# A change to a kernel

A Trainium2 kernel in raw Bass for eight cores. Each change is traced through the code before it is run; then its result is given, and at the end why.

## The inputs

The reference program's inputs, by name, type and shape, before any split over the cores:

~~~text
x: float32 [2, 512, 1024]
ctx_4096: float32 [2, 1024, 1024]
L0_attn_Wq: float32 [1024, 1024]
L0_attn_Wk: float32 [1024, 1024]
L0_attn_Wv: float32 [1024, 1024]
L0_attn_Wo: float32 [1024, 1024]
L0_xattn_x1_scale: float32 [1]
L0_xattn_x1_zp: float32 [1]
L0_xattn_x2_scale: float32 [1]
L0_xattn_x2_zp: float32 [1]
L0_ffn_gate_w: float32 [2752, 1024]
L0_ffn_up_w: float32 [2752, 1024]
L0_ffn_down_w: float32 [1024, 2752]
L0_ffn_gate_a: float32 [16, 1024]
L0_ffn_gate_b: float32 [2752, 16]
L0_ffn_up_a: float32 [16, 1024]
L0_ffn_up_b: float32 [2752, 16]
L0_ffn_down_a: float32 [16, 2752]
L0_ffn_down_b: float32 [1024, 16]
~~~

## The kernel

This version passes the check below. Parts that the changes do not touch are left out, as marked.

~~~python
import numpy as np
import concourse.bass as bass
from concourse import mybir
F32 = mybir.dt.float32
F32R = mybir.dt.float32r
BF16 = mybir.dt.bfloat16
FP16 = mybir.dt.float16
ALU = mybir.AluOpType
ACT = mybir.ActivationFunctionType
AX = mybir.AxisListType
NCORES = 8
P = 128
BATCH, SEQ, D = 2, 512, 1024
NK = D // P
KC = SEQ // P
NH, HD = 32, 32
HG = P // HD
NG = NH // HG
HALF = 512
HH = HALF // HD
# ... lines 21 to 25 left out
SM_SCALE = np.float32(1.0) / np.sqrt(np.float32(HD))
# ... lines 27 to 29 left out
KCH = 4
NB = (FH + HALF - 1) // HALF
LASTW = FH - (NB - 1) * HALF
DW = D + RANK
DCOL = ((0, 346, 346), (346, 348, 348), (694, 346, 330))
# ... lines 35 to 41 stand in the diff
def _ffn_chunks():
    order, gate, up, down = [], {}, {}, {}
    n = NATT
    for b in range(NB):
        if b < NB - 1:
# ... lines 47 to 60 left out
FFN, GATE, UP, DOWN = _ffn_chunks()
NCH = NATT + len(FFN)
# ... lines 63 to 65 left out
LOW = ["G" if c in (0, 1, O0 + 1, O0 + 2, O0 + 3) else "V" for c in range(NCH)]
RAW_CYCLE = ["e4", "b1", "e0", "e1", "e2", "e3", "b2", "b3", "e5", "e6", "e7", "b4", "b0"]
def raw_slot(c):
    return f"b{c % BASE_RAW}" if c < NATT else RAW_CYCLE[(c - NATT) % len(RAW_CYCLE)]
RAW_USERS = {}
for _c in range(NCH):
    RAW_USERS.setdefault(raw_slot(_c), []).append(_c)
# ... lines 73 to 82 stand in the diff
WARM = (70, 20, 65)
def at_slot(i, lag):
    n = (i - lag) // HG
    return n if (i - lag) % HG == 0 and 0 <= n < NG else None
def scored(i):
    first = i - SCORE_LAG
    return (first, first + 1) if first % 2 == 0 and 0 <= first < NH else ()
def loaded_count(c):
# ... lines 91 to 97 stand in the diff
    return used_count(PROJ.index((kind, h, 1)), t)
def wait(eng, sem, count):
    if count > 0:
        eng.wait_ge(sem, count)
class Memory:
    def __init__(self, nc, start):
        self.nc, self.top = nc, start
    def new(self, name, shape, dt):
        size = int(np.prod(shape[1:])) * (2 if dt in (BF16, FP16) else 4)
        at = self.top
        self.top += -(-size // 32) * 32
        return self.nc.alloc_sbuf_tensor_at(name, shape, dt, offset=at), at
    def over(self, at, name, shape, dt):
        return self.nc.alloc_sbuf_tensor_at(name, shape, dt, offset=at)
def build_program(nc):
# ... lines 113 to 124 left out
    mem = Memory(nc, 1152)
    xT_hi, at_region = mem.new("xT_hi", [P, NK, SEQ], F32R)
    xT_lo, _ = mem.new("xT_lo", [P, NK, SEQ], F32R)
    vp = [None, None]
    vp[0], _ = mem.new("vp0", [P, KC, HH, 3 * HD], BF16)
    k_rot, at_keys = mem.new("k_rot", [P, 2, SEQ], F32)
    kT_hi, _ = mem.new("kT_hi", [P, 2, SEQ], F32R)
    kT_lo, _ = mem.new("kT_lo", [P, 2, SEQ], F32R)
    vp[1], at_v1 = mem.new("vp1", [P, KC, HH, 3 * HD], BF16)
    NCR = 3
    c_raw = [mem.over(at_keys + 4 * D * i, f"c_raw{i}", [P, D], F32) for i in range(NCR)]
    assert at_keys + 4 * D * NCR <= at_v1
    ext_raw = [mem.over(at_region + 4 * SLOT * i, f"ext_raw{i}", [P, SLOT], F32) for i in range(EXT_RAW)]
    ext_lo = [mem.over(at_region + 4 * SLOT * i, f"ext_lo{i}", [P, SLOT], F32R) for i in range(EXT_RAW)]
# ... lines 139 to 151 stand in the diff
    db_raw = mem.over(at_q2 + 16 * HALF, "db_raw", [R3, D], F32)
    db_st = mem.over(at_q2 + 16 * HALF + 4 * D, "db_st", [R3, D], F32R)
    qT_hi, at_qT = mem.new("qT_hi", [P, NG, P], F32R)
    qT_lo, at_qT_lo = mem.new("qT_lo", [P, NG, P], F32R)
    x3T_hi = mem.over(at_qT, "x3T_hi", [P, NK, P], F32R)
    x3T_lo = mem.over(at_qT_lo, "x3T_lo", [P, NK, P], F32R)
    NPT = 3
# ... lines 159 to 165 stand in the diff
    t_st = mem.over(at_pT + 12 * NK * R3, "t_st", [R3, P], F32R)
    assert 12 * NK * R3 + 4 * P <= 4 * NPT * KC * P + 4 * NPROB * SEQ
    rope, at_rope = mem.new("rope", [P, 2, 2, HALF], F32)
    gb_raw = [mem.over(at_rope + 8 * HALF * i, f"gb_raw{i}", [R3, 2, HALF], F32) for i in range(2)]
    xres, _ = mem.new("xres", [P, D], F32)
    attn, at_attn = mem.new("attn", [P, D], F32)
    xn = mem.over(at_attn, "xn", [P, D], F32)
    angles = mem.over(at_attn, "angles", [P, 2, KC, HG, HD], F32)
    sil = mem.over(at_attn, "sil", [P, HALF], F32)
    hid = mem.over(at_attn + 4 * HALF, "hid", [P, HALF], F32)
    aT_hi, at_aT = mem.new("aT_hi", [P, NK, P], F32R)
    aT_lo, at_aT_lo = mem.new("aT_lo", [P, NK, P], F32R)
    NHT = HALF // P
    hT_hi = mem.over(at_aT, "hT_hi", [P, 2, NHT, P], F32R)
    hT_lo = mem.over(at_aT_lo, "hT_lo", [P, 2, NHT, P], F32R)
    colsum, _ = mem.new("colsum", [P, D], F32)
    rope_k, at_rope_k = mem.new("rope_k_sb", [P, 2, SEQ], F32)
    code = mem.over(at_rope_k, "code", [P, D], BF16)
    q1T = mem.over(at_rope_k + 2 * D, "q1T", [P, NK, P], BF16)
    tab, _ = mem.new("tab_sb", [P, P + 2 * HD + 2 * KC * HD], F32)
    ident_b, _ = mem.new("ident_b", [P, P], BF16)
    ones, _ = mem.new("ones", [P, P], BF16)
    t2, _ = mem.new("t2", [P, R3], F32)
    t2_st, _ = mem.new("t2_st", [R3, P], F32R)
    scal, _ = mem.new("scal", [P, 13], F32)
    stats, _ = mem.new("stats", [P, KC + 2, 2, 6], F32)
    mv, _ = mem.new("mv", [P, KC + 2, 2], F32)
    var, _ = mem.new("var", [P, KC + 2], F32)
    dev, _ = mem.new("dev", [P, KC + 2], F32)
    rstd, _ = mem.new("rstd", [P, KC + 2], F32)
    newt, _ = mem.new("newt", [P, KC + 2], F32)
    neg_max, _ = mem.new("neg_max", [P, NH], F32)
    sums, _ = mem.new("sums", [P, NH], F32)
    rinv, _ = mem.new("rinv", [P, NH], F32)
    warm, _ = mem.new("warm", [P, 2], F32)
    eps, _ = mem.new("eps", [P, 1], F32)
    shift, _ = mem.new("shift", [P, KC + 2], F32)
    ident = tab[:, 0:P]
# ... lines 204 to 207 left out
    bank = [nc.alloc_psum_tensor(f"bank{i}", [P, HALF], F32) for i in range(8)]
# ... lines 209 to 218 left out
    def width(c):
        if c < NATT:
            return KCH * HALF
        kind, b, _ = FFN[c - NATT]
        return {"g": KCH * HALF, "u": KCH * HALF, "gu": KCH * 2 * LASTW}.get(kind, 2 * DW)
    def chunk_source(c):
        if c < NATT:
            return watt[c]
        kind, b, i = FFN[c - NATT]
        if kind in "gu" and kind != "gu":
# ... lines 229 to 243 left out
    x_turned, x_hi_made, x_lo_made = sem("x_turned"), sem("x_hi_made"), sem("x_lo_made")
    rope_ab, rope_c = sem("rope_ab"), sem("rope_c")
    angles_made, angles_turned, rope_k_made, keys_made, k_swapped, k_sin, k_cos, k_sum, k_hi, k_lo = (sem(n) for n in (
        "angles_made", "angles_turned", "rope_k_made", "keys_made", "k_swapped", "k_sin", "k_cos", "k_sum", "k_hi", "k_lo"))
    rope_turned, rope_hi, rope_lo = sem("rope_turned"), sem("rope_hi"), sem("rope_lo")
    v1_made, v_rest, v2_made, v3_made = (sem(n) for n in ("v1_made", "v_rest", "v2_made", "v3_made"))
    c_scaled, c_clipped, c_coded = sem("c_scaled"), sem("c_clipped"), sem("c_coded")
    score_done, max_made, exp_done = sem("score_done"), sem("max_made"), sem("exp_done")
    p_turned, p_hi_made, p_lo_made, av_done = (sem(n) for n in ("p_turned", "p_hi_made", "p_lo_made", "av_done"))
    rinv_made, o_summed, o_normed = sem("rinv_made"), sem("o_summed"), sem("o_normed")
    a_turned, a_hi_made, a_lo_made = sem("a_turned"), sem("a_hi_made"), sem("a_lo_made")
# ... lines 255 to 267 left out
    S_BANK = [4, 5]
    O_BANK = 7
    Y_BANK = [2, 3]
    C_BANK = [0, 1]
    D_BANK = [5, 6, 7]
    L_BANK = [5, 6, 0]
# ... lines 274 to 281 stand in the diff
        return 2 * (b % 2) + (b < NB - 1)
    def block_width(b):
        return HALF if b < NB - 1 else LASTW
    block = nc.Block()
    with block:
        @block.sync
        def _(sp):
            def load_chunk(c):
                s = raw_slot(c)
                n = RAW_USERS[s].index(c)
                if n > 0:
                    sp.wait_ge(*chunk_done(RAW_USERS[s][n - 1]))
                elif s[0] == "e":
                    i = int(s[1:])
                    if i <= 3:
                        sp.wait_ge(keys_made, NG)
                    if i in (3, 4):
                        sp.wait_ge(av_done, HH)
                    elif i == 5:
                        sp.wait_ge(score_done, NH)
# ... lines 302 to 309 stand in the diff
                    at = slice(2 * P * (pair % 2), 2 * P * (pair % 2 + 1))
                    for i in range(2):
                        sp.dma_start(raw(c)[:, 8 * P * i:8 * P * (i + 1)].rearrange("p (k c) -> p k c", k=KCH),
                                     watt[K0 + 2 * (pair // 2) + i][:, :, at]).then_inc(raw_loaded[s], 16)
                elif src is not None:
                    sp.dma_start(raw(c)[:, 0:width(c)], src.rearrange("p k c -> p (k c)")).then_inc(raw_loaded[s], 16)
                else:
                    _, b, i = FFN[c - NATT]
                    m = NHT * b + 2 * i
                    sp.dma_start(raw(c)[:, :].rearrange("p (m c) -> p m c", m=2),
                                 wdown[m:m + 2].rearrange("m p c -> p m c")).then_inc(raw_loaded[s], 16)
            def load_context(i):
                wait(sp, c_coded, i - NCR + 1)
                sp.dma_start(c_raw[i % NCR][:, :], ctx_in[i]).then_inc(c_loaded[i % NCR], 16)
            def load_gu_b(b):
                n = block_width(b)
                if b < 2:
                    sp.wait_ge(rope_turned, 2)
                else:
                    sp.wait_ge(gb_lo, b - 1)
                sp.dma_start(gb_raw[b % 2][:, :, 0:n], gu_b[:, :, b * HALF:b * HALF + n]).then_inc(gb_loaded[b % 2], 16)
            for t in range(KC):
                for h in range(2):
                    cols = slice(h * HALF, (h + 1) * HALF)
                    sp.dma_start((xtile[t] if t else xres)[:, cols], x_in[t][:, cols]).then_inc(x_loaded[t][h], 16)
                if t == 1:
                    sp.dma_start(tab[:, :], tab_in).then_inc(tab_loaded, 16)
                    load_chunk(0)
# ... lines 338 to 354 stand in the diff
            after_attention = NATT + RAW_CYCLE.index("e6")
            for c in range(NATT, NCH):
                if c == after_attention:
                    sp.wait_ge(av_done, NH)
                    sp.dma_start(a_raw[:, :, :], gu_a).then_inc(a_loaded, 16)
                if c == NATT + len(RAW_CYCLE):
                    sp.wait_ge(prod_done, 2)
                    sp.dma_start(db_raw[:, :], down_b).then_inc(db_loaded, 16)
                for b in range(2, NB):
                    if c == min(GATE[b] - 8 + len(RAW_CYCLE), NCH - 1):
                        load_gu_b(b)
                load_chunk(c)
            for i, j in enumerate(LAST_BANKS):
                at, _, n = DCOL[j]
                sp.wait_ge(y_done, i + 1)
                sp.dma_start(out[:, at:at + n], xres[:, at:at + n]).then_inc(stored, 16)
            sp.wait_ge(stored, 16 * len(DCOL))
        @block.tensor
        def _(pe):
            def weights_hi(c):
                pe.wait_ge(*high_count(c))
# ... lines 376 to 390 left out
            def project(c, t, parts=(0, 1, 2)):
                kind, h, i = PROJ[c]
                dst = bank[Q_BANK[h] if kind == "q" else t][:, :]
                last = product(c, dst, lambda k: xT_hi[:, KCH * i + k, t * P:(t + 1) * P],
                               lambda k: xT_lo[:, KCH * i + k, t * P:(t + 1) * P], HALF, i == 0, i == 1, parts)
                if 2 in parts:
                    last.then_inc(used, 1)
            def turn_x(t):
                for h in range(2):
                    pe.wait_ge(ln_x[t % 2], 2 * (t // 2) + h + 1)
                    wait(pe, x_lo_made, 2 * (t - 2) + h + 1 if t >= 2 else 0)
                    for k in range(KCH):
                        last = pe.transpose(bank[X_BANK[t % 2][h]][:, k * P:(k + 1) * P],
                                            xtile[t][:, (KCH * h + k) * P:(KCH * h + k + 1) * P], ident)
                    last.then_inc(x_turned, 1)
            def project_keys(g, quarter):
                c = K0 + g // 2
                if quarter == 0:
                    weights_hi(c)
                    if g < 2:
# ... lines 411 to 417 stand in the diff
                n = len(steps) // QUARTERS
                for j in range(n * quarter, n * (quarter + 1)):
                    w, x, k = steps[j]
                    if j == 2 * NK:
                        weights_lo(c)
                    last = pe.matmul(bank[g % 2][:, :], w[:, k, P * (g % 2):P * (g % 2 + 1)], x[:, k, :],
                                     start=(j == 0), stop=(j == len(steps) - 1))
                if quarter == QUARTERS - 1:
                    last.then_inc(keys_made, 1)
            def turn_angles():
                pe.wait_ge(angles_made, 2)
                for i in range(2):
                    for t in range(KC):
                        last = pe.transpose(bank[5 + i][:, t * P:(t + 1) * P],
                                            angles[:, i, t, :, :].rearrange("p j d -> p (j d)"), ident)
                    last.then_inc(angles_turned, 1)
            def turn_rope(h):
                pe.wait_ge(rope_ab, h + 1)
                pe.wait_ge(rope_c, h + 1)
                for g in range(HALF // P):
                    last = pe.transpose(bank[Q_BANK[h]][:, g * P:(g + 1) * P],
                                        rope[:, h, 0, g * P:(g + 1) * P], ident)
                last.then_inc(rope_turned, 1)
            def score(pair):
                g = pair[0] // HG
                if pair[0] % HH == 0:
                    pe.wait_ge(rope_lo, pair[0] // HH + 1)
                wait(pe, exp_done, pair[0])
                pe.wait_ge(k_lo, g + 1)
                for n, (q, k) in enumerate(((qT_hi, kT_hi), (qT_hi, kT_lo), (qT_lo, kT_hi))):
                    for i in pair:
                        rows = slice(HD * (i % HG), HD * (i % HG + 1))
                        last = pe.matmul(bank[S_BANK[i % 2]][:, :], q[rows, g, :], k[rows, g % 2, :],
                                         start=(n == 0), stop=(n == 2))
                        if n == 2:
                            last.then_inc(score_done, 1)
            def turn_prob(i):
                pe.wait_ge(exp_done, i + 1)
# ... lines 456 to 462 stand in the diff
                last.then_inc(p_turned, 1)
            def attend(i):
                if i == 0:
                    pe.wait_ge(v3_made, 2 * KC)
# ... lines 467 to 469 left out
                if i % HG == 0:
                    wait(pe, o_summed, i // HG)
                dst = bank[O_BANK][:, 3 * HD * (i % HG):3 * HD * (i % HG + 1)]
                for c in range(KC):
                    high = (pT_hi, 3 * HD)
                    low = (pT_lo, 2 * HD)
                    for part, n in ((high, low) if c == 0 else (low, high)):
                        last = pe.matmul(dst[:, 0:n], part[:, i % NPT, c * P:(c + 1) * P], vp[i // HH][:, c, i % HH, 0:n],
                                         start=(c == 0 and n == 3 * HD), stop=(c == KC - 1 and n == 3 * HD))
# ... lines 479 to 487 stand in the diff
                    pe.wait_ge(v_rest, 2 * KC)
                for h in range(2):
                    c, k = O0 + 2 * (g // KCH) + h, g % KCH
                    if k == 0:
                        weights_hi(c)
                        weights_lo(c)
                    hi, lo = weights(c, HALF)
                    for part, (a, w) in enumerate(((aT_hi, hi), (aT_lo, hi), (aT_hi, lo))):
                        last = pe.matmul(bank[Y_BANK[h]][:, :], a[:, g, :], w[:, k, :], start=(g == 0 and part == 0),
                                         stop=(g == NG - 1 and part == 2))
# ... lines 498 to 517 left out
            for pair in ((0, 1), (2, 3)):
                for c in range(2):
                    for t in pair:
                        pe.wait_ge(x_hi_made, 2 * t + PROJ[c][2] + 1)
                        weights_hi(c)
                        project(c, t, (0,))
                        pe.wait_ge(x_lo_made, 2 * t + PROJ[c][2] + 1)
                        project(c, t, (1,))
                for c in range(2):
                    for t in pair:
# ... lines 528 to 551 stand in the diff
                if scored(i):
                    score(scored(i))
                if 0 <= i - TURN_LAG < NH:
                    turn_prob(i - TURN_LAG)
                if 0 <= i - AV_LAG < NH:
                    attend(i - AV_LAG)
                if i in (NH + 6, NH + 7):
                    add_residual(i - NH - 6)
                if i == OUT_SLOT[-2] + 1:
                    pe.wait_ge(c_coded, NK)
                    pe.wait_ge(exp_done, NH)
                    column_sums(0, 0)
                if i in OUT_SLOT:
                    output_product(OUT_SLOT.index(i))
# ... lines 566 to 625 left out
            def turn_hidden(b):
                pe.wait_ge(hid_made, b + 1)
                wait(pe, h_lo_made, b)
# ... lines 629 to 633 left out
            def turn_t2():
                pe.wait_ge(t2_made, 1)
                pe.transpose(bank[H_BANK][0:R3, 0:P], t2[:, :], ident).then_inc(t2_turned, 1)
            def lora_term(j):
                at, _, n = DCOL[j]
                pe.matmul(bank[L_BANK[j]][:, 0:n], t2_st[:, :], db_st[:, at:at + n],
                          start=(j == 2), stop=True).then_inc(lora_done, 1)
            def down(b, between=None):
                tiles = -(-block_width(b) // P)
                for first in range(0, tiles, 2):
                    c = DOWN[b] + first // 2
                    pair = range(first, min(first + 2, tiles))
# ... lines 646 to 649 left out
                    for i, (n, m, j) in enumerate(steps):
# ... lines 651 to 661 left out
                        at, cols, _ = DCOL[j]
# ... lines 663 to 685 left out
        def _(act):
            def split_high(c):
                s = raw_slot(c)
                act.wait_ge(raw_loaded[s], loaded_count(c))
                if c >= NW:
                    act.wait_ge(*chunk_done(c - NW))
                nc.scalar.activation(w_hi[:, c % NW, 0:width(c)], raw(c)[:, 0:width(c)], ACT.Copy).then_inc(w_hi_made, 1)
# ... lines 693 to 710 left out
            def x_high(t):
                for h in range(2):
                    act.wait_ge(x_turned, 2 * t + h + 1)
                    nc.scalar.activation(xT_hi[:, KCH * h:KCH * (h + 1), t * P:(t + 1) * P],
                                         bank[X_BANK[t % 2][h]][:, :].rearrange("p (k t) -> p k t", k=KCH),
                                         ACT.Copy).then_inc(x_hi_made, 1)
            def rope_high(h):
                act.wait_ge(rope_turned, h + 1)
                nc.scalar.activation(qT_hi[:, KCH * h:KCH * (h + 1), :],
                                     bank[Q_BANK[h]][:, :].rearrange("p (g t) -> p g t", g=KCH),
                                     ACT.Copy).then_inc(rope_hi, 1)
            def keys_high(g):
                act.wait_ge(k_sum, g + 1)
                wait(act, score_done, HG * (g - 1))
                nc.scalar.activation(kT_hi[:, g % 2, :], bank[g % 2][:, :], ACT.Copy).then_inc(k_hi, 1)
            def value_first(v):
                h, t = v // KC, v % KC
                act.wait_ge(used, project_count("v", h, t))
                nc.scalar.activation(vp[h][:, t, :, 0:HD],
                                     bank[t][:, :].rearrange("p (h d) -> p h d", d=HD), ACT.Copy).then_inc(v1_made, 1)
# ... lines 731 to 734 left out
            def exponent(i):
                act.wait_ge(max_made, i + 1)
                wait(act, p_turned, i - NPROB + 1)
                nc.scalar.activation(prob[:, i % NPROB, :], bank[S_BANK[i % 2]][:, :], ACT.Exp, bias=neg_max[:, i:i + 1],
                                     accum_out=sums[:, i:i + 1]).then_inc(exp_done, 1)
            def prob_high(i):
                act.wait_ge(p_turned, i + 1)
                wait(act, av_done, i - NPT + 1)
                nc.scalar.activation(pT_hi[:, i % NPT, :], bank[p_bank(i)][:, :], ACT.Copy,
# ... lines 744 to 750 stand in the diff
            root(1, 0, 2)
            normalise(1)
            x_high(0)
            x_high(1)
            split_high(1)
            root(2, 2, 2)
            normalise(3)
            act.wait_ge(tab_loaded, 16)
            nc.scalar.activation(ident_b[:, :], ident, ACT.Copy)
            x_high(2)
            x_high(3)
# ... lines 762 to 791 stand in the diff
                    attn_high(at_slot(i, NORM_LAG))
                if 0 <= i - TURN_LAG < NH:
                    prob_high(i - TURN_LAG)
                for n in scored(i):
                    exponent(n)
                if at_slot(i, QUARTERS) is not None:
                    keys_high(at_slot(i, QUARTERS))
# ... lines 799 to 805 stand in the diff
            root(3, KC)
            for j in range(2, 4):
                split_quarter(NATT + 2, j)
            for h in range(2):
                act.wait_ge(col_done, h + 1)
                nc.scalar.activation(colsum[:, h * HALF:(h + 1) * HALF], bank[S_BANK[h]][:, :], ACT.Copy).then_inc(col_made, 1)
            act.wait_ge(code_affine, 1)
            cols = slice(HALF, D)
            nc.scalar.activation(xn[:, cols], bank[Y_BANK[1]][:, :], ACT.Identity, scale=CSC, bias=CBI).then_inc(code_scaled, 1)
            act.wait_ge(code_turned, 1)
            nc.scalar.activation(q1T[:, 0:KCH, :], bank[6][:, :].bitcast(BF16)[:, 0:HALF].rearrange("p (k t) -> p k t", k=KCH),
                                 ACT.Copy).then_inc(q1_out[0], 1)
            act.wait_ge(a_loaded, 16)
            nc.scalar.activation(a_hi[:, :, :], a_raw[:, :, :], ACT.Copy).then_inc(ga_hi, 1)
            split_high(NATT + 3)
            def lora_high(b):
# ... lines 822 to 827 left out
                nc.scalar.activation(gb_st[b % 2][:, :, 0:n], gb_raw[b % 2][:, :, 0:n], ACT.Copy).then_inc(gb_hi, 1)
            root(4, KC + 1)
            nc.scalar.activation(warm[:, 0:1], warm[:, 1:2], ACT.Silu)
            for h in range(2):
                act.wait_ge(x3_turned, h + 1)
                nc.scalar.activation(x3T_hi[:, KCH * h:KCH * (h + 1), :],
                                     bank[4 + h][:, :].rearrange("p (k t) -> p k t", k=KCH), ACT.Copy).then_inc(x3_hi_made, 1)
# ... lines 835 to 837 left out
            nc.scalar.activation(t_st[:, :], bank[6][0:R3, 0:P], ACT.Copy).then_inc(t_hi, 1)
            lora_high(1)
            def silu(b):
                act.wait_ge(used, used_count(GATE[b] + 1))
                wait(act, hid_made, b)
# ... lines 843 to 854 left out
            for c in range(NATT + NW, NCH + NW):
# ... lines 856 to 864 left out
                if c == GATE[2] + NW:
                    act.wait_ge(db_loaded, 16)
                    nc.scalar.activation(db_st[:, :], db_raw[:, :], ACT.Copy).then_inc(db_hi, 1)
# ... lines 868 to 870 left out
            nc.scalar.activation(t2[:, :].rearrange("p (c r) -> p c r", c=3)[:, :, 0:RANK],
                                 bank[D_BANK[2]][:, cols - RANK:cols].unsqueeze(1).broadcast_to([P, 3, RANK]),
                                 ACT.Copy).then_inc(t2_made, 1)
            act.wait_ge(t2_turned, 1)
            nc.scalar.activation(t2_st[:, :], bank[H_BANK][0:R3, 0:P], ACT.Copy).then_inc(t2_hi, 1)
        @block.gpsimd
        def _(pool):
            def split_low(c):
                if LOW[c] == "G":
                    pool.wait_ge(*high_count(c))
                    n = width(c)
                    nc.gpsimd.tensor_tensor(low(c)[:, 0:n], raw(c)[:, 0:n], w_hi[:, c % NW, 0:n].bitcast(F32),
                                            ALU.subtract).then_inc(low_made["G"], 1)
# ... lines 884 to 886 left out
            def keys_sine(g):
                pool.wait_ge(k_swapped, g + 1)
                if g == 0:
                    pool.wait_ge(rope_k_made, 2)
                nc.gpsimd.tensor_tensor(k_rot[:, g % 2, :], k_rot[:, g % 2, :], rope_k[:, 1, :], ALU.mult).then_inc(k_sin, 1)
            def value_third(v):
                h, t = v // KC, v % KC
                pool.wait_ge(v2_made, v + 1)
                nc.gpsimd.tensor_tensor(vp[h][:, t, :, 2 * HD:3 * HD],
                                        rope[:, v % 4 // 2, v % 2, :].rearrange("p (h d) -> p h d", d=HD),
# ... lines 897 to 905 stand in the diff
                if g in (2, 4, 6):
                    pool.wait_ge(o_normed, g - 1)
                    split_low(O0 + g // 2)
        @block.vector
        def _(dve):
# ... lines 911 to 915 left out
            def split_low(c):
                if LOW[c] == "V":
                    dve.wait_ge(*high_count(c))
                    n = width(c)
                    nc.vector.tensor_tensor(low(c)[:, 0:n], raw(c)[:, 0:n], w_hi[:, c % NW, 0:n].bitcast(F32),
                                            ALU.subtract).then_inc(low_made["V"], 1)
            def norm_stats(n, src, h):
                return nc.vector.bn_stats(stats[:, n, h, :], src[:, h * HALF:(h + 1) * HALF])
            def norm_root(k, n, m=1):
                at = slice(n, n + m)
# ... lines 926 to 936 left out
                else:
                    link(nc.vector.tensor_tensor(newt[:, at], rstd[:, at], rstd[:, at], ALU.mult))
                    link(nc.vector.tensor_tensor(newt[:, at], newt[:, at], var[:, at], ALU.mult))
                link(nc.vector.tensor_scalar(newt[:, at], newt[:, at], -0.5, 1.5, ALU.mult, ALU.add))
            def norm_scale(n, m=1):
                return nc.vector.tensor_tensor(rstd[:, n:n + m], rstd[:, n:n + m], newt[:, n:n + m], ALU.mult)
            def normalise(n, dst, src):
                for h in range(2):
                    cols = slice(h * HALF, (h + 1) * HALF)
                    nc.vector.tensor_scalar(dst[:, cols], src[:, cols], mv[:, n, 0:1], rstd[:, n:n + 1],
                                            ALU.subtract, ALU.mult).then_inc(ln_x[0], 1)
            def x_low(t):
                for h in range(2):
                    dve.wait_ge(x_hi_made, 2 * t + h + 1)
                    dst = (slice(None), slice(KCH * h, KCH * (h + 1)), slice(t * P, (t + 1) * P))
                    nc.vector.tensor_tensor(xT_lo[dst], bank[X_BANK[t % 2][h]][:, :].rearrange("p (k t) -> p k t", k=KCH),
# ... lines 953 to 960 stand in the diff
                nc.vector.tensor_tensor(a, src, cos_q.unsqueeze(1).broadcast_to([P, HH, HD]), ALU.mult)
                half = HD // 2
                for to, frm in ((0, half), (half, 0)):
                    last = nc.vector.tensor_tensor(b[:, :, to:to + half], src[:, :, frm:frm + half],
                                                   sin_q[:, to:to + half].unsqueeze(1).broadcast_to([P, HH, half]), ALU.mult)
                last.then_inc(rope_ab, 1)
            def rope_low(h):
                dve.wait_ge(rope_hi, h + 1)
                at = slice(KCH * h, KCH * (h + 1))
                nc.vector.tensor_tensor(qT_lo[:, at, :], bank[Q_BANK[h]][:, :].rearrange("p (g t) -> p g t", g=KCH),
                                        qT_hi[:, at, :].bitcast(F32), ALU.subtract).then_inc(rope_lo, 1)
            def keys_swap(g):
                dve.wait_ge(keys_made, g + 1)
                if g == 0:
                    dve.wait_ge(rope_k_made, 2)
                nc.vector.stream_shuffle(k_rot[:, g % 2, :], bank[g % 2][:, :], swap).then_inc(k_swapped, 1)
                dve.wait_ge(k_swapped, g + 1)
                nc.vector.tensor_tensor(bank[g % 2][:, :], bank[g % 2][:, :], rope_k[:, 0, :], ALU.mult).then_inc(k_cos, 1)
# ... lines 979 to 982 left out
            def keys_low(g):
                dve.wait_ge(k_hi, g + 1)
                nc.vector.tensor_tensor(kT_lo[:, g % 2, :], bank[g % 2][:, :], kT_hi[:, g % 2, :].bitcast(F32),
                                        ALU.subtract).then_inc(k_lo, 1)
            def value_parts(v):
                h, t = v // KC, v % KC
# ... lines 989 to 994 stand in the diff
                nc.vector.tensor_copy(vp[h][:, t, :, HD:2 * HD], rest).then_inc(v2_made, 1)
            def context_codes(i):
                dve.wait_ge(c_scaled, i + 1)
                nc.vector.tensor_scalar(c_raw[i % NCR][:, :], c_raw[i % NCR][:, :], 0.0, QMAX, ALU.max, ALU.min).then_inc(c_clipped, 1)
# ... lines 999 to 1001 left out
            def maximum(i):
                dve.wait_ge(score_done, i + 1)
                nc.vector.tensor_reduce(neg_max[:, i:i + 1], bank[S_BANK[i % 2]][:, :], AX.X, ALU.max,
                                        negate=True).then_inc(max_made, 1)
# ... lines 1006 to 1009 left out
            def attn_sums(g):
                dve.wait_ge(av_done, HG * (g + 1))
                nc.vector.tensor_reduce(attn[:, g * P:(g + 1) * P].rearrange("p (j d) -> p j d", d=HD),
                                        bank[O_BANK][:, 0:3 * P].rearrange("p (j c d) -> p j d c", c=3, d=HD),
                                        AX.X, ALU.add).then_inc(o_summed, 1)
            def attn_norm(g):
                heads = slice(HG * g, HG * (g + 1))
                dve.wait_ge(o_summed, g + 1)
                dve.wait_ge(rinv_made, g + 1)
                dst = attn[:, g * P:(g + 1) * P].rearrange("p (j d) -> p j d", d=HD)
                nc.vector.scalar_tensor_tensor(out=dst, in0=dst, scalar=1.0 / P_SCALE,
                                               in1=rinv[:, heads].unsqueeze(2).broadcast_to([P, HG, HD]),
                                               op0=ALU.mult, op1=ALU.mult).then_inc(o_normed, 1)
            def attention_slot(i):
                group = at_slot(i, SUM_LAG)
                if at_slot(i, NORM_LAG) is not None:
                    attn_low(at_slot(i, NORM_LAG))
                if at_slot(i, QUARTERS) is not None:
                    keys_swap(at_slot(i, QUARTERS))
                if group is not None:
# ... lines 1030 to 1039 stand in the diff
                    attn_norm(group)
                if at_slot(i, QUARTERS) is not None:
# ... lines 1042 to 1048 stand in the diff
            nc.vector.memset(eps[:, :], EPS).then_inc(eps_made, 1)
            nc.vector.memset(t2[:, :], 0.0)
            def load_stats(t):
                for h in range(2):
                    dve.wait_ge(x_loaded[t][h], 16)
                    last = norm_stats(t, xtile[t] if t else xres, h)
                link(last)
            def tile_scales(t):
# ... lines 1057 to 1059 left out
                normalise(t, xtile[t], xtile[t] if t else xres)
# ... lines 1061 to 1070 left out
            split_low(0)
# ... lines 1072 to 1074 left out
            nc.vector.reciprocal(R1, S1)
            nc.vector.tensor_tensor(S12, S1, S2, ALU.mult)
            nc.vector.tensor_scalar(D1, Z1, -1.0, QMID, ALU.mult, ALU.add)
            link(nc.vector.tensor_scalar(D2, Z2, -1.0, QMID, ALU.mult, ALU.add))
            nc.vector.tensor_tensor(S12D1, S12, D1, ALU.mult)
# ... lines 1080 to 1118 stand in the diff
            for h in range(2):
                dve.wait_ge(used, used_count(O0 + 2 + h))
                ins = nc.vector.bn_stats(stats[:, n2, h, :], bank[Y_BANK[h]][:, :])
            link(ins)
            norm_root(3, n2)
# ... lines 1124 to 1127 left out
            for h in range(2):
                cols = slice(h * HALF, (h + 1) * HALF)
# ... lines 1130 to 1186 left out
            def hidden(b):
                dve.wait_ge(sil_made, b + 1)
                dve.wait_ge(used, used_count(UP[b] + 1))
                wait(dve, h_turned, b)
                n = block_width(b)
                at = 0 if b < NB - 1 else n
                nc.vector.tensor_tensor(hid[:, 0:n], sil[:, 0:n], bank[up_bank(b)][:, at:at + n], ALU.mult).then_inc(hid_made, 1)
# ... lines 1194 to 1219 left out
            at, _, n = DCOL[2]
            nc.vector.tensor_tensor(xres[:, at:at + n], xres[:, at:at + n], bank[D_BANK[2]][:, 0:n], ALU.add).then_inc(y_added, 1)
# ... lines 1222 to 1224 left out
            for i, j in enumerate(LAST_BANKS):
                at, _, n = DCOL[j]
                dve.wait_ge(lora_done, i + 1)
                nc.vector.tensor_tensor(xres[:, at:at + n], xres[:, at:at + n], bank[L_BANK[j]][:, 0:n], ALU.add).then_inc(y_done, 1)
# ... lines 1229 to 1262 left out
    for core in range(NCORES):
# ... lines 1264 to 1267 left out
        maps.append(dict(o, x=np.ascontiguousarray(a["x"][b].reshape(KC, P, D)[order]),
                         ctx=np.ascontiguousarray(a["ctx_4096"][b].reshape(NK, P, D)),
                         tab=np.ascontiguousarray(np.concatenate(tab, 1))))
# ... lines 1271 to 1279 left out
~~~

## The check

Each version is built for the chip and then run in the instruction-level simulator with its race detector on. The run must end, and the outputs must be finite and agree with the reference within bounds. A version can fail by a data race, a semaphore race, a deadlock, NaN or inf, wrong values, a read of memory that it has not written, or a refusal by the build. The simulator fills memory that was never written with NaN and refuses most reads of bytes that still belong to an earlier tile.

## Change 1, to the kernel above

~~~diff
--- before.py
+++ after.py
@@ -35,7 +35,7 @@
 LAST_BANKS = (2, 0, 1)
 TURN_T2, FIRST_LORA = 9, 3
 SLOT = 2 * DW
-PROJ = [(kind, h, i) for kind in "vqk" for h in range(2) for i in range(2)]
+PROJ = [(kind, h, i) for kind, h in (("v", 0), ("q", 0), ("v", 1), ("q", 1), ("k", 0), ("k", 1)) for i in range(2)]
 K0 = 8
 O0 = len(PROJ)
 NATT = O0 + 4
@@ -73,10 +73,10 @@
 def low_count(c):
     return sum(e == LOW[c] for e in LOW[:c + 1])
 QUARTERS = 4
-SCORE_LAG, TURN_LAG, AV_LAG = 6, 8, 9
-SUM_LAG, NORM_LAG = 13, 14
-HIGH_SLOT = ((O0 + 1, 8), (O0 + 2, 16), (O0 + 3, 24), (NATT, 32), (NATT + 1, 37))
-OUT_SLOT = [17, 21, 25, 29, 33, 37, 40, 44]
+SCORE_LAG, TURN_LAG, AV_LAG = 7, 9, 10
+SUM_LAG, NORM_LAG = 14, 15
+HIGH_SLOT = ((O0 + 1, 8), (O0 + 2, 16), (O0 + 3, 24), (NATT, 34), (NATT + 1, 39))
+OUT_SLOT = [18, 22, 26, 30, 33, 37, 41, 45]
 TWO_BANKS = 26
 KEY_SLOTS = QUARTERS * NG
 NSLOT = OUT_SLOT[-1] + 1
@@ -91,7 +91,7 @@
     users = RAW_USERS[raw_slot(c)]
     return sum(32 if K0 <= n < O0 else 16 for n in users[:users.index(c) + 1])
 UNITS = [(0, 0), (0, 1), (1, 0), (1, 1), (0, 2), (0, 3), (1, 2), (1, 3)]
-UNITS += [(c, t) for c in range(2, NCH) if not K0 <= c < O0 for t in range(KC if c < 4 else 1)]
+UNITS += [(c, t) for c in range(2, NCH) if not K0 <= c < O0 for t in range(KC if c in (4, 5) else 1)]
 def used_count(c, t=None):
     return max(i for i, unit in enumerate(UNITS) if unit[0] == c and t in (None, unit[1])) + 1
 def project_count(kind, h, t):
@@ -139,13 +139,11 @@
     assert at_region + 4 * SLOT * 3 <= at_region + 8 * NK * SEQ <= at_region + 4 * SLOT * 4
     assert at_region + 4 * SLOT * 5 <= at_keys and at_region + 4 * SLOT * 6 <= at_v1
     assert at_region + 4 * SLOT * EXT_RAW <= mem.top
-    base_raw, base_lo, at_base = [], [], []
+    base_raw, base_lo = [], []
     for i in range(BASE_RAW):
         one, at = mem.new(f"base_raw{i}", [P, SLOT], F32)
         base_raw.append(one)
         base_lo.append(mem.over(at, f"base_lo{i}", [P, SLOT], F32R))
-        at_base.append(at)
-    xtile = [mem.over(at_base[(4, 4, 3, 3)[t]] + 4 * D * (t % 2), f"xtile{t}", [P, D], F32) for t in range(KC)]
     w_hi, _ = mem.new("w_hi", [P, NW, SLOT], F32R)
     q2, at_q2 = mem.new("q2", [P, NK, D], BF16)
     gb_st = [mem.over(at_q2 + 8 * HALF * i, f"gb_st{i}", [R3, 2, HALF], F32R) for i in range(2)]
@@ -159,7 +157,9 @@
     pT_hi, at_pT = mem.new("pT_hi", [P, NPT, KC * P], FP16)
     pT_lo, _ = mem.new("pT_lo", [P, NPT, KC * P], FP16)
     NPROB = 3
-    prob, _ = mem.new("prob", [P, NPROB, SEQ], F32)
+    prob, at_prob = mem.new("prob", [P, NPROB, SEQ], F32)
+    xtile = [mem.over(at_v1 + 4 * D * t if t < 3 else at_prob, f"xtile{t}", [P, D], F32) for t in range(KC)]
+    assert 4 * D * 3 <= 2 * KC * HH * 3 * HD and 4 * D <= 4 * NPROB * SEQ
     a_raw = mem.over(at_pT, "a_raw", [P, NK, R3], F32)
     a_hi = mem.over(at_pT + 4 * NK * R3, "a_hi", [P, NK, R3], F32R)
     a_lo = mem.over(at_pT + 8 * NK * R3, "a_lo", [P, NK, R3], F32R)
@@ -274,8 +274,7 @@
     H_BANK = 4
     def p_bank(i):
         return 0 if i >= TWO_BANKS and i % 2 == TWO_BANKS % 2 else 6
-    def a_bank(g):
-        return g % 2 if g < NG - 3 else 1
+    a_cols = slice(3 * P, 4 * P)
     def gate_bank(b):
         return 2 * (b % 2)
     def up_bank(b):
@@ -302,8 +301,6 @@
                         sp.wait_ge(av_done, HH)
                     elif i > 5:
                         sp.wait_ge(av_done, NH)
-                elif c in (3, 4):
-                    sp.wait_ge(x_turned, 2 * KC)
                 src = chunk_source(c)
                 if K0 <= c < O0:
                     pair = c - K0
@@ -338,17 +335,17 @@
                     load_chunk(1)
             load_chunk(2)
             sp.dma_start(scal[:, 0:4], quant_in.partition_broadcast(P)).then_inc(quant_loaded, 16)
+            load_chunk(3)
             for i in range(NCR):
                 load_context(i)
-            load_chunk(3)
             load_chunk(4)
             for i in range(NCR, 2 * NCR):
                 load_context(i)
-            load_chunk(5)
-            load_chunk(6)
+            for c in range(5, 9):
+                load_chunk(c)
             for i in range(2 * NCR, NK):
                 load_context(i)
-            for c in range(7, NATT):
+            for c in range(9, NATT):
                 load_chunk(c)
             load_gu_b(0)
             load_gu_b(1)
@@ -411,7 +408,6 @@
                         pe.wait_ge(v_rest, KC + g + 1)
                     else:
                         pe.wait_ge(k_lo, g - 1)
-                    wait(pe, a_lo_made, g - HG + 1)
                 hi, lo = (w.rearrange("p (k c) -> p k c", k=NK)
                           for w in (w_hi[:, c % NW, 0:KCH * HALF], low(c)[:, 0:KCH * HALF]))
                 steps = [(w, x, k) for w, x in ((hi, xT_hi), (hi, xT_lo), (lo, xT_hi)) for k in range(NK)]
@@ -456,7 +452,6 @@
                 wait(pe, p_lo_made, i if i < TWO_BANKS else i - 1)
                 if i == TWO_BANKS:
                     pe.wait_ge(k_lo, NG - 1)
-                    pe.wait_ge(a_lo_made, NG - 3)
                 for c in range(KC):
                     last = pe.transpose(bank[p_bank(i)][:, c * P:(c + 1) * P],
                                         prob[:, i % NPROB, c * P:(c + 1) * P], ident)
@@ -479,9 +474,8 @@
                 last.then_inc(av_done, 1)
             def turn_attn(g):
                 pe.wait_ge(o_normed, g + 1)
-                pe.wait_ge(k_lo, min(g + 3, NG))
-                wait(pe, a_lo_made, g if g > NG - 3 else 0)
-                pe.transpose(bank[a_bank(g)][:, 0:P], attn[:, g * P:(g + 1) * P], ident).then_inc(a_turned, 1)
+                wait(pe, a_lo_made, g)
+                pe.transpose(bank[O_BANK][:, a_cols], attn[:, g * P:(g + 1) * P], ident).then_inc(a_turned, 1)
             def output_product(g):
                 pe.wait_ge(a_lo_made, g + 1)
                 if g == 0:
@@ -528,24 +522,24 @@
                         project(c, t, (2,))
                     if pair[0] == 0:
                         turn_x(2 + c)
-            for c in range(2, 4):
-                if c == 3:
+            for c in range(2, K0):
+                weights_hi(c)
+                if PROJ[c][0] == "q":
+                    project(c, 0)
+                    continue
+                for t in range(KC):
+                    if c == 4:
+                        pe.wait_ge(v_rest, t + 1)
+                    project(c, t, (0, 1) if c == 4 else (0, 1, 2))
+                for t in range(KC if c == 4 else 0):
+                    project(c, t, (2,))
+                if c == 4:
+                    turn_rope(0)
                     turn_angles()
-                weights_hi(c)
-                for t in range(KC):
-                    if c == 2:
-                        pe.wait_ge(v_rest, t + 1)
-                    project(c, t, (0, 1) if c == 2 else (0, 1, 2))
-                for t in range(KC if c == 2 else 0):
-                    project(c, t, (2,))
-            for c in range(4, K0):
-                weights_hi(c)
-                project(c, 0)
-            turn_rope(0)
             for i in range(NSLOT):
                 if i < KEY_SLOTS:
                     project_keys(i // QUARTERS, i % QUARTERS)
-                if i == 2:
+                if i == 3:
                     turn_rope(1)
                 if at_slot(i, NORM_LAG) is not None:
                     turn_attn(at_slot(i, NORM_LAG))
@@ -744,7 +738,7 @@
                                      scale=P_SCALE).then_inc(p_hi_made, 1)
             def attn_high(g):
                 act.wait_ge(a_turned, g + 1)
-                nc.scalar.activation(aT_hi[:, g, :], bank[a_bank(g)][:, 0:P], ACT.Copy).then_inc(a_hi_made, 1)
+                nc.scalar.activation(aT_hi[:, g, :], bank[O_BANK][:, a_cols], ACT.Copy).then_inc(a_hi_made, 1)
             act.wait_ge(const_made, 1)
             act.wait_ge(eps_made, 1)
             nc.scalar.activation(warm[:, 0:1], warm[:, 1:2], ACT.Sqrt)
@@ -762,30 +756,31 @@
             nc.scalar.activation(warm[:, 0:1], warm[:, 1:2], ACT.Exp)
             split_high(2)
             split_high(3)
+            for v in range(2):
+                value_first(v)
             act.wait_ge(scal_made, 1)
             for i in range(NCR):
                 context_affine(i)
-            for v in range(KC):
+            for v in range(2, KC):
                 value_first(v)
             split_high(4)
+            split_high(5)
             for i in range(NCR, 2 * NCR):
                 context_affine(i)
-            split_high(5)
             split_high(6)
+            split_high(7)
+            split_high(8)
+            rope_high(0)
+            for i in range(2):
+                act.wait_ge(angles_turned, i + 1)
+                nc.scalar.activation(rope_k[:, i, :], bank[5 + i][:, :], ACT.Copy).then_inc(rope_k_made, 1)
+            split_high(9)
             for v in range(KC, 2 * KC):
                 value_first(v)
             for i in range(2 * NCR, NK):
                 context_affine(i)
-            for i in range(2):
-                act.wait_ge(angles_turned, i + 1)
-                nc.scalar.activation(rope_k[:, i, :], bank[5 + i][:, :], ACT.Copy).then_inc(rope_k_made, 1)
-            split_high(7)
-            split_high(8)
-            split_high(9)
-            split_high(10)
-            rope_high(0)
-            split_high(11)
-            split_high(12)
+            for c in range(10, 13):
+                split_high(c)
             rope_high(1)
             for i in range(NSLOT):
                 if at_slot(i, NORM_LAG) is not None:
@@ -799,7 +794,7 @@
                 for c, first in HIGH_SLOT:
                     if first <= i < first + 4:
                         split_quarter(c, i - first)
-                if i == NH + 8:
+                if i == NH + 9:
                     nc.scalar.activation(warm[:, 0:1], warm[:, 1:2], ACT.Sqrt)
             for j in range(2):
                 split_quarter(NATT + 2, j)
@@ -897,9 +892,9 @@
                                         vp[h][:, t, :, HD:2 * HD], ALU.subtract).then_inc(v3_made, 1)
             for c in range(2):
                 split_low(c)
-            for v in range(2 * KC):
-                value_third(v)
             for h in range(2):
+                for v in range(KC * h, KC * (h + 1)):
+                    value_third(v)
                 rope_sum(h)
             for g in range(NG):
                 keys_sine(g)
@@ -953,8 +948,7 @@
                                             xT_hi[dst].bitcast(F32), ALU.subtract).then_inc(x_lo_made, 1)
             def rope_products(h):
                 dve.wait_ge(used, project_count("q", h, 0))
-                if h == 0:
-                    dve.wait_ge(v3_made, 2 * KC)
+                dve.wait_ge(v3_made, KC * (h + 1))
                 src = bank[Q_BANK[h]][:, :].rearrange("p (h d) -> p h d", d=HD)
                 a = rope[:, h, 0, :].rearrange("p (h d) -> p h d", d=HD)
                 b = rope[:, h, 1, :].rearrange("p (h d) -> p h d", d=HD)
@@ -989,6 +983,8 @@
                 rest = rope[:, v % 4 // 2, v % 2, :].rearrange("p (h d) -> p h d", d=HD)
                 dve.wait_ge(v1_made, v + 1)
                 wait(dve, v3_made, v - 3)
+                if v == KC:
+                    dve.wait_ge(rope_turned, 1)
                 nc.vector.tensor_tensor(rest, bank[t][:, :].rearrange("p (h d) -> p h d", d=HD), vp[h][:, t, :, 0:HD],
                                         ALU.subtract).then_inc(v_rest, 1)
                 dve.wait_ge(v_rest, v + 1)
@@ -1030,10 +1026,10 @@
                     heads = slice(HG * group, HG * (group + 1))
                     nc.vector.reciprocal(rinv[:, heads], sums[:, heads]).then_inc(rinv_made, 1)
                     attn_sums(group)
+                for n in scored(i):
+                    maximum(n)
                 if at_slot(i, QUARTERS + 1) is not None:
                     keys_low(at_slot(i, QUARTERS + 1))
-                for n in scored(i):
-                    maximum(n)
                 if 0 <= i - TURN_LAG < NH:
                     prob_low(i - TURN_LAG)
                 if group is not None:
@@ -1042,7 +1038,7 @@
                     keys_sum(at_slot(i, QUARTERS))
             def attn_low(g):
                 dve.wait_ge(a_hi_made, g + 1)
-                nc.vector.tensor_tensor(aT_lo[:, g, :], bank[a_bank(g)][:, 0:P], aT_hi[:, g, :].bitcast(F32),
+                nc.vector.tensor_tensor(aT_lo[:, g, :], bank[O_BANK][:, a_cols], aT_hi[:, g, :].bitcast(F32),
                                         ALU.subtract).then_inc(a_lo_made, 1)
             nc.vector.memset(warm[:, :], 1.0)
             nc.vector.memset(ones[:, :], 1.0).then_inc(const_made, 1)
@@ -1080,39 +1076,40 @@
             link(nc.vector.tensor_tensor(KDD, D1, D2, ALU.mult))
             link(nc.vector.tensor_scalar(KDD, KDD, float(D), None, ALU.mult))
             nc.vector.reciprocal(R2, S2).then_inc(scal_made, 1)
-            for c in range(1, 4):
-                split_low(c)
+            split_low(2)
+            split_low(3)
+            for v in range(2):
+                value_parts(v)
             dve.wait_ge(tab_loaded, 16)
             for i in range(2):
                 nc.vector.tensor_copy(angles[:, i, :, :, :],
                                       cos_sin_k[:, i, :, :].unsqueeze(2).broadcast_to([P, KC, HG, HD])).then_inc(angles_made, 1)
             for i in range(NCR):
                 context_codes(i)
-            for v in range(KC):
+            for v in range(2, KC):
                 value_parts(v)
             split_low(4)
+            rope_products(0)
+            split_low(5)
             for i in range(NCR, 2 * NCR):
                 context_codes(i)
-            split_low(5)
             split_low(6)
+            rope_low(0)
+            for c in range(7, 10):
+                split_low(c)
             for v in range(KC, 2 * KC):
                 value_parts(v)
             for i in range(2 * NCR, NK):
                 context_codes(i)
-            split_low(7)
-            split_low(8)
-            rope_products(0)
-            split_low(9)
-            rope_low(0)
+            split_low(10)
             rope_products(1)
-            split_low(10)
-            rope_low(1)
-            split_low(11)
             for i in range(NSLOT):
                 attention_slot(i)
-                if i == QUARTERS:
-                    split_low(12)
-                if i == NH + 7:
+                if i == 3:
+                    rope_low(1)
+                if i in (5, 6):
+                    split_low(6 + i)
+                if i == NH + 9:
                     split_low(NATT)
             n2, n3 = KC, KC + 1
             split_low(NATT + 1)
~~~

### Trace

1. Hunks in order.
 - PROJ becomes v0,q0,v1,q1,k0,k1. Lags and slots: SCORE 7, TURN 9, AV 10, SUM 14, NORM 15, new HIGH_SLOT and OUT_SLOT. UNITS gives four tiles to c in (4,5).
 - `xtile` moves from base_raw 3/4 to vp1 (t<3) and prob (t=3).
 - `a_bank` becomes `a_cols` = columns 384:512 of O_BANK (bank 7).
 - SP drops the x_turned wait for chunks 3,4 and reorders the loads.
 - PE drops two a_lo_made waits, and turn_attn, the projection order and turn_rope(1) change.
 - ACT, Pool and DVE are reordered to match. rope_products waits `KC * (h + 1)`, value_parts(4) waits rope_turned 1, and maxima precede keys_low.

2. PROJ and UNITS. PROJ indices: v0=0,1; q0=2,3; v1=4,5; q1=6,7; k=8..11. PE's increments of `used`: eight for c=0,1, then c=2:1, c=3:1, c=4:4 (the parts-(2,) loop, t ascending), c=5:4, c=6:1, c=7:1. UNITS lists exactly this, so project_count("v",1,t) points at chunk 5 and "q",0 at chunk 3. The host packing of `watt` is left out; K0 and O0 keep their values.

3. xtile. vp1 has 4*16*96*2 = 12288 bytes and three tiles take 3*4096 = 12288. prob has 6144 against 4096. c_raw ends at or before at_v1 by the assert. Could vp1 or prob be rewritten while PE still reads xtile? vp1 is first written by value_first(4), which waits on `used` for chunk 5, issued after all turn_x; its matmuls complete after them, since the Trainium skill's TensorE page says matmuls complete in program order. prob is first written by exponent(0), after score_done. Chunks 3 and 4 no longer share bytes with xtile, so the removed x_turned wait is not needed.

4. Rope buffer. value_parts(v) uses rope[:, v%4//2, v%2]. v=4,5 reuse rope[:,0], which rope_products(0) fills after v3_made 4. v=4 waits rope_turned 1, which follows rope_c 1 (Pool's sum) and PE's read. v=6 waits v3_made 3 and v=7 waits 4, so rope[:,1] is free. rope_products(1) waits v3_made 8. The load of gb_raw waits rope_turned 2. No unordered reuse is found here.

5. Does the new order cycle before the slots? PE at c=4 waits v_rest 1..4, served by value_first 0..3 and value_parts 0..3. turn_rope(0) needs rope_products(0), which follows split_low(4); split_high(4) follows value_first(3) on ACT. Pool reaches rope_sum(0) after value_third 0..3. ACT's split_high(5..8) wait chunk_done(c-NW). NW is left out, but the earlier code ran split_high(12) before ACT's keys_high(0), while PE's score at slot 6 needs k_lo 1 before chunk 8 ends at slot 7. The passing code therefore implies NW of at least 5. Then split_high(9) needs at most chunk 4, split_high(10) chunk 5 and split_high(12) chunk 7, none depending on the slots. rope_low(0) waits rope_high(0), after split_high(8), which needs at most chunk 3. SP loads chunk 9 after contexts 6,7, which need c_coded 4 and 5, available after context_codes(3..5). No cycle.

6. turn_rope(1) at slot 3. PE waits rope_ab 2 and rope_c 2, both produced before DVE's slots; ACT's rope_high(1) precedes its slots; DVE's rope_low(1) comes after its slot 3. Could the first score, at slot 7, overwrite a Q bank still being read? It waits k_lo 1, issued by keys_low(0) in DVE slot 5, behind rope_low(1) on a strict FIFO queue. On that queue k_lo's own increment, on the later DVE instruction, covers the earlier `rope_low(1)` too. Q_BANK is left out, so this is as far as it goes.

7. Slots. scored(7) = (0,1); keys_low(0) is at slot 5. At i=4g+5 the moved maxima cover heads 4g-2 and 4g-1, of group g-1, so they need nothing from keys_low(g). Last: head 31 is exponentiated at slot 37, turned at 40 and attended at 41. turn_attn(7) is at 43 and OUT_SLOT ends at 45, so NSLOT is 46. split_high of 13 starts at slot 8, when chunk 8 (slot 7) is finished; 17 at slot 39 needs chunk 12, finished at slot 30. split_low(NATT) at 41 follows quarters 34..37. These counts fit.

8. Removed a_lo_made waits in project_keys and turn_prob guarded banks 0 and 1. The attention transposes no longer touch those banks, so their removal matches. The replacement is `wait(pe, a_lo_made, g)` in turn_attn, which protects a_cols from the next transpose only.

9. Bank 7 in the attention slots. In slots 10 to 45 PE writes it in attend (`dst` columns 0..383) and turn_attn (columns 384..511). DVE's attn_sums reads 0..383. Now ACT's attn_high and DVE's attn_low also read 384..511. Does the transpose disturb accumulation? Each attend(i) issues its whole group, start to stop, without interruption; turn_attn falls between groups. The first_mm clearing of bits leaves data alone, so the sums survive.

10. Is every ACT or DVE read of bank 7 separated from PE's writes? Slot 15 on PE: turn_attn(0) with a_turned, then score and turn_prob(6), then attend(5). attend(5) writes bank 7 columns 96..191. Its printed conditions: `if i % HG == 0: wait(pe, o_summed, i // HG)`, and 5 % 4 = 1, so no wait. ACT in slot 15 does `act.wait_ge(a_turned, g + 1)` and reads bank 7; DVE's attn_low(0) follows a_hi_made and reads it again. No printed wait holds attend(5) for a_lo_made 1.

11. Could the prob waits order it? Lines 467 to 469 of attend are left out. If they await p_hi_made 6 and p_lo_made 6, these come from prob_high(5) in ACT slot 14 and prob_low(5) in DVE slot 14, both before attn_high(0) and attn_low(0) in slot 15. turn_prob(6) before it waits at least exp_done 7 and p_lo_made 6: exponent(6) is at slot 13. score's exp_done wait in slot 15 (heads 8,9) is for 8: exponent(7) is also at slot 13. None reaches slot 15's attn_high. attend(6) in slot 16 needs prob_high(6), after attn_high(0), so the exposed head is 5, and likewise 9, 13, up to 29.

12. Does disjoint columns save it? The Trainium skill's PSUM page says a TensorE write and a ScalarE or VectorE read of one bank in one 32-partition quadrant collide even at disjoint columns, raise PSUM_COLLISION, and must be guarded by bank. All 128 partitions are used by both. Byte ranges alone show no overlap, so a detector comparing only bytes would miss it; the stated check counts a PSUM bank conflict as a race.

13. Weighing. Order of chunks, rope reuse, xtile and slot counts close. The unguarded pair is attend(4g+5) against attn_high(g) and attn_low(g) in bank 7, met first at slot 15; the a_turned release and the next PE writes are close together, so overlap is likely. The forecast is a failure by a PSUM bank conflict, with the left-out lines of attend as the remaining doubt.

Verdict before the run: it fails with a data race (chance of passing: 27 in 100).

### Result

The version failed with a data race.

~~~text
PsumBankConflict: PSUM bank conflict (core 0): Activation READ(bank7) and the earlier PE WRITE(bank7) both use PSUM bank 7, partitions 0-31, and nothing orders them: the earlier instruction is PE instruction #561 and engine Activation is only synchronized with PE instructions through #543.
Prior Instruction I-970 :  PE Matmult out=[dt.float32@bank7_set+96:[[512, 128], [1, 96]]] in=[dt.bfloat16@vp0_51_set+5088:[[6144, 128], [1, 96]], dt.float16@pT_hi_95_set+1408:[[1536, 128], [1, 128]]] start_tensor_calc=False stop_tensor_calc=True tile_size=(128, 128) tile_position=(0, 0)  update:S[av_done]++1
Current Instruction I-2835 : ACT Activation wait:S[a_turned]>=1 out=[dt.float32r@aT_hi_115_set:[[1024, 128], [1, 128]]] in=[dt.float32@bank7_set+384:[[512, 128], [1, 128]], 0, 1, 0] func=ActivationFunctionType.Copy  update:S[a_hi_made]++1
~~~

## Trying a fix

Step 10 found this pair. The Activation READ waiting `a_turned`>=1 is `attn_high(0)`; PE #561 writes `bank7_set+96`, head 5's columns in `attend(5)`. Activation is synchronized only through PE #543. The repair must hold `attend(4g+5)` for `a_lo_made` g+1, covering both reads.

~~~diff
--- before.py
+++ after.py
@@ -465,4 +465,6 @@
                 if i % HG == 0:
                     wait(pe, o_summed, i // HG)
+                elif i % HG == 1:
+                    wait(pe, a_lo_made, i // HG)
                 dst = bank[O_BANK][:, 3 * HD * (i % HG):3 * HD * (i % HG + 1)]
                 for c in range(KC):
~~~

At heads 5, 9, up to 29 the count is 1 to 7, and head 1 gets none. turn_attn(g) precedes the wait on PE in slot 4g+15; attn_high(g) and attn_low(g) open that slot on ACT and DVE, so no cycle forms. attn_sums(g+1) follows attn_low(g) on DVE. Group 7 is transposed after the last attend. The main risk is a later fault, in left-out lines or beyond slot 15, that the first stop hid. Chance of passing: 84 in 100.

The patched version passed the check.

The pass confirms that holding `attend(4g+5)` for a_lo_made g+1 ends the reported conflict, and that no second fault was hidden behind it in this check; the patched version was not run on a chip. The patch cures the fault and keeps the whole change. It gives up the overlap of that head's matmuls with the ACT and DVE reads of `a_cols`. That both reads are covered follows from the code, since only the ACT pair was reported.

## Why change 1 failed

The rule is bank × quadrant, not columns; the Trainium skill's PSUM page states it. Before the change `attend` alone of the two wrote bank 7: `a_bank` put the transposes into banks 0 and 1, where waits on k_lo and a_lo_made ordered the users.

A chip would be at risk too: that page measures PE-write against ScalarE-read at disjoint columns as PSUM_COLLISION with wrong data, when they overlap in time.

The trace in hindsight. The forecast was right. Steps 10 and 12 decided it. The message confirms the ACT pair; the DVE pair (`attn_low`) is not run separately.

Step 8 holds for the two removed waits taken together; turn_prob's removed wait stood under `i == TWO_BANKS` (26), where p_bank is 0, so it guarded bank 0 alone. Step 12's "the stated check counts a PSUM bank conflict as a race" does not follow from the check as printed, which names a data race but no PSUM bank conflict; the result shows that a bank conflict is counted as one.

Step 11 rested on left-out lines of attend; the result settles that they do not order the pair. Steps 5 and 6 rested on left-out NW, chunk_done and Q_BANK. The patch touches none of those parts, and the patched version passed, so nothing shown points to a deadlock or race there.

To carry over. When a transpose or other PE output moves into spare columns of a PSUM bank that PE keeps writing, check that each ACT or DVE access to the bank, reads included, is ordered against every access that another engine makes to the same bank in the same 32-partition quadrants; disjoint columns do not separate them.
